# Mamba layers: the depthwise convolution's current-token tap with bias, and the skip product, moved from the Scalar engine to the Vector engine

A Trainium2 kernel in raw Bass, reviewed for correctness before it was run.

## The reference

~~~python
import numpy as np
import jax
import jax.numpy as jnp
def _softmax(x, axis=-1):
    return jax.nn.softmax(x, axis=axis)
def _gelu(x):
    return jax.nn.gelu(x, approximate=True)
def _silu(x):
    return jax.nn.silu(x)
def _sigmoid(x):
    return jax.nn.sigmoid(x)
def _layernorm(x, axis=-1, eps=1e-05):
    m = jnp.mean(x, axis=axis, keepdims=True)
    v = jnp.var(x, axis=axis, keepdims=True)
    return (x - m) / jnp.sqrt(v + eps)
def _scatter_add(tgt, idx, src, axis=0):
    return tgt.at[idx].add(src)
def _segment_sum(src, seg, n):
    return jax.ops.segment_sum(src, seg, n)
kernel_name = 'mk_sandwich_d1_jaxref_r4_4530ab'
def setup_inputs(seed: int=0):
    np.random.seed(seed)
    _w = jnp.asarray
    def _L0_attn_setup():
        import jax, jax.numpy as jnp
        import numpy as np
        from jax import lax
        B, L, D = (2, 256, 256)
        N_LAYER, D_STATE, D_CONV = (4, 16, 4)
        E = 2 * D
        DT_RANK = (D + 15) // 16
        EPS = 1e-05
        def rmsnorm(x, w):
            v = jnp.mean(jnp.square(x), axis=-1, keepdims=True)
            return x * lax.rsqrt(v + EPS) * w
        def mamba_mixer(x, ipw, cw, cb, xpw, dtw, dtb, A_log, Dp, opw):
            xz = jnp.einsum('bld,ed->ble', x, ipw)
            xi, z = jnp.split(xz, 2, axis=-1)
            xt = jnp.moveaxis(xi, 1, 2)
            xc = lax.conv_general_dilated(xt, cw[:, None, :], (1,), [(D_CONV - 1, 0)], feature_group_count=E, dimension_numbers=('NCH', 'OIH', 'NCH'))
            xc = jax.nn.silu(xc + cb[None, :, None])
            u = jnp.moveaxis(xc, 1, 2)
            xdb = jnp.einsum('ble,re->blr', u, xpw)
            dt_in, Bm, C = jnp.split(xdb, [DT_RANK, DT_RANK + D_STATE], axis=-1)
            dt = jax.nn.softplus(jnp.einsum('blr,er->ble', dt_in, dtw) + dtb)
            A = -jnp.exp(A_log)
            def step(h, inp):
                dt_t, B_t, C_t, u_t = inp
                dA = jnp.exp(dt_t[..., None] * A)
                h = dA * h + (dt_t * u_t)[..., None] * B_t[:, None, :]
                return (h, jnp.einsum('ben,bn->be', h, C_t))
            h0 = jnp.zeros((x.shape[0], E, D_STATE), x.dtype)
            xs = (jnp.moveaxis(dt, 1, 0), jnp.moveaxis(Bm, 1, 0), jnp.moveaxis(C, 1, 0), jnp.moveaxis(u, 1, 0))
            _, ys = lax.scan(step, h0, xs)
            y = jnp.moveaxis(ys, 0, 1) + u * Dp
            y = y * jax.nn.silu(z)
            return jnp.einsum('ble,de->bld', y, opw)
        key = jax.random.key(seed)
        ks = jax.random.split(key, 8)
        s = 0.02
        A_log = jnp.broadcast_to(jnp.log(jnp.arange(1, D_STATE + 1, dtype=jnp.float32)), (N_LAYER, E, D_STATE)) + 0.0
        return {'hidden_states': jax.random.normal(ks[0], (B, L, D), jnp.float32), 'in_proj_w': jax.random.normal(ks[1], (N_LAYER, 2 * E, D), jnp.float32) * s, 'conv_w': jax.random.normal(ks[2], (N_LAYER, E, D_CONV), jnp.float32) * 0.2, 'conv_b': jnp.zeros((N_LAYER, E), jnp.float32), 'x_proj_w': jax.random.normal(ks[3], (N_LAYER, DT_RANK + 2 * D_STATE, E), jnp.float32) * s, 'dt_proj_w': jax.random.normal(ks[4], (N_LAYER, E, DT_RANK), jnp.float32) * 0.1, 'dt_proj_b': jnp.full((N_LAYER, E), -4.6, jnp.float32), 'A_log': A_log, 'D_param': jnp.ones((N_LAYER, E), jnp.float32), 'out_proj_w': jax.random.normal(ks[5], (N_LAYER, D, E), jnp.float32) * s, 'norm_w': jnp.ones((N_LAYER, D), jnp.float32), 'norm_f_w': jnp.ones((D,), jnp.float32)}
    _L0_attn_in = _L0_attn_setup()
    def _L0_ffn_setup():
        import jax, jax.numpy as jnp
        import numpy as np
        D_IN, D_HID = (256, 1024)
        def _ternary(key, shape):
            return jax.random.randint(key, shape, -1, 2).astype(jnp.float32)
        def _tlin(x, w, s):
            return jnp.einsum('bsi,oi->bso', x, w) * s
        key = jax.random.key(seed)
        ks = jax.random.split(key, 12)
        inv = lambda fan: 1.0 / np.sqrt(fan).astype(np.float32)
        return {'x': jax.random.normal(ks[0], (4, 512, D_IN), dtype=jnp.float32), 'w1_w': _ternary(ks[1], (D_HID, D_IN)), 'w1_s': jax.random.uniform(ks[2], (D_HID,), dtype=jnp.float32) * inv(D_IN), 'w2_w': _ternary(ks[3], (D_HID, D_IN)), 'w2_s': jax.random.uniform(ks[4], (D_HID,), dtype=jnp.float32) * inv(D_IN), 'h1_w': _ternary(ks[5], (D_HID, D_HID)), 'h1_s': jax.random.uniform(ks[6], (D_HID,), dtype=jnp.float32) * inv(D_HID), 'h2_w': _ternary(ks[7], (D_HID, D_HID)), 'h2_s': jax.random.uniform(ks[8], (D_HID,), dtype=jnp.float32) * inv(D_HID), 'w3_w': _ternary(ks[9], (D_IN, D_HID)), 'w3_s': jax.random.uniform(ks[10], (D_IN,), dtype=jnp.float32) * inv(D_HID)}
    _L0_ffn_in = _L0_ffn_setup()
    _d = {'L0_attn_hidden_states': _L0_attn_in['hidden_states'], 'L0_attn_in_proj_w': _L0_attn_in['in_proj_w'], 'L0_attn_conv_w': _L0_attn_in['conv_w'], 'L0_attn_conv_b': _L0_attn_in['conv_b'], 'L0_attn_x_proj_w': _L0_attn_in['x_proj_w'], 'L0_attn_dt_proj_w': _L0_attn_in['dt_proj_w'], 'L0_attn_dt_proj_b': _L0_attn_in['dt_proj_b'], 'L0_attn_A_log': _L0_attn_in['A_log'], 'L0_attn_D_param': _L0_attn_in['D_param'], 'L0_attn_out_proj_w': _L0_attn_in['out_proj_w'], 'L0_attn_norm_w': _L0_attn_in['norm_w'], 'L0_attn_norm_f_w': _L0_attn_in['norm_f_w'], 'L0_ffn_w1_w': _L0_ffn_in['w1_w'], 'L0_ffn_w1_s': _L0_ffn_in['w1_s'], 'L0_ffn_w2_w': _L0_ffn_in['w2_w'], 'L0_ffn_w2_s': _L0_ffn_in['w2_s'], 'L0_ffn_h1_w': _L0_ffn_in['h1_w'], 'L0_ffn_h1_s': _L0_ffn_in['h1_s'], 'L0_ffn_h2_w': _L0_ffn_in['h2_w'], 'L0_ffn_h2_s': _L0_ffn_in['h2_s'], 'L0_ffn_w3_w': _L0_ffn_in['w3_w'], 'L0_ffn_w3_s': _L0_ffn_in['w3_s']}
    _x0 = _d['L0_attn_hidden_states']
    _d['L0_attn_hidden_states'] = jax.random.normal(jax.random.fold_in(jax.random.key(seed), 1), (4, 1024, 256), dtype=_x0.dtype)
    del _x0
    return _d
def reference(L0_attn_hidden_states, L0_attn_in_proj_w, L0_attn_conv_w, L0_attn_conv_b, L0_attn_x_proj_w, L0_attn_dt_proj_w, L0_attn_dt_proj_b, L0_attn_A_log, L0_attn_D_param, L0_attn_out_proj_w, L0_attn_norm_w, L0_attn_norm_f_w, L0_ffn_w1_w, L0_ffn_w1_s, L0_ffn_w2_w, L0_ffn_w2_s, L0_ffn_h1_w, L0_ffn_h1_s, L0_ffn_h2_w, L0_ffn_h2_s, L0_ffn_w3_w, L0_ffn_w3_s):
    def _L0_attn_ref(hidden_states, in_proj_w, conv_w, conv_b, x_proj_w, dt_proj_w, dt_proj_b, A_log, D_param, out_proj_w, norm_w, norm_f_w):
        import jax, jax.numpy as jnp
        import numpy as np
        from jax import lax
        B, L, D = (2, 256, 256)
        N_LAYER, D_STATE, D_CONV = (4, 16, 4)
        E = 2 * D
        DT_RANK = (D + 15) // 16
        EPS = 1e-05
        def rmsnorm(x, w):
            v = jnp.mean(jnp.square(x), axis=-1, keepdims=True)
            return x * lax.rsqrt(v + EPS) * w
        def mamba_mixer(x, ipw, cw, cb, xpw, dtw, dtb, A_log, Dp, opw):
            xz = jnp.einsum('bld,ed->ble', x, ipw)
            xi, z = jnp.split(xz, 2, axis=-1)
            xt = jnp.moveaxis(xi, 1, 2)
            xc = lax.conv_general_dilated(xt, cw[:, None, :], (1,), [(D_CONV - 1, 0)], feature_group_count=E, dimension_numbers=('NCH', 'OIH', 'NCH'))
            xc = jax.nn.silu(xc + cb[None, :, None])
            u = jnp.moveaxis(xc, 1, 2)
            xdb = jnp.einsum('ble,re->blr', u, xpw)
            dt_in, Bm, C = jnp.split(xdb, [DT_RANK, DT_RANK + D_STATE], axis=-1)
            dt = jax.nn.softplus(jnp.einsum('blr,er->ble', dt_in, dtw) + dtb)
            A = -jnp.exp(A_log)
            def step(h, inp):
                dt_t, B_t, C_t, u_t = inp
                dA = jnp.exp(dt_t[..., None] * A)
                h = dA * h + (dt_t * u_t)[..., None] * B_t[:, None, :]
                return (h, jnp.einsum('ben,bn->be', h, C_t))
            h0 = jnp.zeros((x.shape[0], E, D_STATE), x.dtype)
            xs = (jnp.moveaxis(dt, 1, 0), jnp.moveaxis(Bm, 1, 0), jnp.moveaxis(C, 1, 0), jnp.moveaxis(u, 1, 0))
            _, ys = lax.scan(step, h0, xs)
            y = jnp.moveaxis(ys, 0, 1) + u * Dp
            y = y * jax.nn.silu(z)
            return jnp.einsum('ble,de->bld', y, opw)
        h, residual = (hidden_states, None)
        for i in range(N_LAYER):
            residual = h if residual is None else h + residual
            hn = rmsnorm(residual, norm_w[i])
            h = mamba_mixer(hn, in_proj_w[i], conv_w[i], conv_b[i], x_proj_w[i], dt_proj_w[i], dt_proj_b[i], A_log[i], D_param[i], out_proj_w[i])
        return rmsnorm(h + residual, norm_f_w)
    def _L0_ffn_ref(x, w1_w, w1_s, w2_w, w2_s, h1_w, h1_s, h2_w, h2_s, w3_w, w3_s):
        import jax, jax.numpy as jnp
        import numpy as np
        D_IN, D_HID = (256, 1024)
        def _ternary(key, shape):
            return jax.random.randint(key, shape, -1, 2).astype(jnp.float32)
        def _tlin(x, w, s):
            return jnp.einsum('bsi,oi->bso', x, w) * s
        h = jax.nn.silu(_tlin(x, w1_w, w1_s)) * _tlin(x, w2_w, w2_s)
        h = jax.nn.gelu(_tlin(h, h1_w, h1_s), approximate=False)
        h = jax.nn.gelu(_tlin(h, h2_w, h2_s), approximate=False)
        return _tlin(h, w3_w, w3_s)
    x = L0_attn_hidden_states
    x = x + _layernorm(_L0_attn_ref(_layernorm(x, axis=-1), L0_attn_in_proj_w, L0_attn_conv_w, L0_attn_conv_b, L0_attn_x_proj_w, L0_attn_dt_proj_w, L0_attn_dt_proj_b, L0_attn_A_log, L0_attn_D_param, L0_attn_out_proj_w, L0_attn_norm_w, L0_attn_norm_f_w), axis=-1)
    x = x + _layernorm(_L0_ffn_ref(_layernorm(x, axis=-1), L0_ffn_w1_w, L0_ffn_w1_s, L0_ffn_w2_w, L0_ffn_w2_s, L0_ffn_h1_w, L0_ffn_h1_s, L0_ffn_h2_w, L0_ffn_h2_s, L0_ffn_w3_w, L0_ffn_w3_s), axis=-1)
    return x
_drawn_inputs = setup_inputs
def setup_inputs(seed=0):
    import zlib
    import numpy as np
    out = dict(_drawn_inputs(seed))
    spreads = {'L0_attn_conv_b': (0.0, 0.8),
     'L0_attn_dt_proj_b': (-4.599999904632568, 0.6),
     'L0_attn_D_param': (1.0, 0.6),
     'L0_attn_norm_w': (1.0, 0.6),
     'L0_attn_norm_f_w': (1.0, 0.2)}
    factors = {'L0_attn_in_proj_w': 7.322,
     'L0_attn_conv_w': 8.0,
     'L0_attn_x_proj_w': 8.0,
     'L0_attn_dt_proj_w': 8.0,
     'L0_attn_A_log': 8.0,
     'L0_attn_out_proj_w': 6.919}
    for name, (base, spread) in spreads.items():
        noise = np.random.default_rng([zlib.crc32(name.encode()), seed]).standard_normal(out[name].shape)
        drawn = base * np.exp(spread * noise) if base else spread * noise
        out[name] = jnp.asarray(drawn.astype(out[name].dtype))
    for name, factor in factors.items():
        out[name] = (out[name] * factor).astype(out[name].dtype)
    return out
~~~

## The kernel before

This version passed the check below.

Parts that the change does not touch are left out, as marked.

~~~python
from contextlib import ExitStack
import concourse.bass as bass
from concourse import mybir
ALU = mybir.AluOpType
ACT = mybir.ActivationFunctionType
F32 = mybir.dt.float32
F32R = mybir.dt.float32r
I32 = mybir.dt.int32
P = 128
BATCH, LENGTH, DIM = 4, 1024, 256
LAYERS, STATES, TAPS = 4, 16, 4
INNER = 2 * DIM
RANK = DIM // 16
HIDDEN = 1024
EPS = 1e-5
TOK = 512
NT = TOK // P
DC = DIM // P
EC = INNER // P
HC = HIDDEN // P
HALVES = LENGTH // TOK
GROUP = 4
NG = STATES // GROUP
STEPS = NG * EC
BC = 2 * STATES
POOL_STEPS = {7: 9, 12: 14, 14: 15}
PAIR = 2
ROUNDS = BATCH * LAYERS
PER_PAIR = PAIR * LAYERS
SLOTS = ROUNDS + (BATCH // PAIR) * PAIR
V_NORM = 0
V_CONV = V_NORM + DC
V_CBIAS = V_CONV + EC * TAPS
V_DTBIAS = V_CBIAS + EC
V_SKIP = V_DTBIAS + EC
V_ALL = V_SKIP + EC
def past(count):
    return not isinstance(count, int) or count > 0
def await_hc(engine, hc_made, hc_pool_made, unit, steps):
    by_pool = sum(k < steps for k in POOL_STEPS)
    for made, count, per_unit in ((hc_made, steps - by_pool, STEPS - len(POOL_STEPS)),
                                  (hc_pool_made, by_pool, len(POOL_STEPS))):
        total = per_unit * unit + count
        if past(total):
            engine.wait_ge(made, total)
def slot_of(rnd):
    return rnd + PAIR * (rnd // PER_PAIR)
def layer_of(rnd):
    return (rnd % PER_PAIR) // PAIR
# ... lines 50 to 58 left out
def normalise_input(nc, x, residual, weights, exact):
# ... lines 60 to 66 left out
    RING = 3
    with ExitStack() as ctx:
        def sb(name, shape):
            return ctx.enter_context(nc.sbuf_tensor(name, shape, F32))
        def sem(name):
            return ctx.enter_context(nc.semaphore(name))
# ... lines 73 to 80 left out
        rounded = [ctx.enter_context(nc.sbuf_tensor(f"pre_rounded{i}", [P, cols], F32R)) for i in range(2)]
# ... lines 82 to 84 left out
        exact_sb = ctx.enter_context(nc.sbuf_tensor("pre_exact", [1, 1], I32))
        lost_all = ctx.enter_context(nc.psum_tensor("pre_lost_all", [P, TOK], F32))
# ... lines 87 to 133 left out
        def _(act):
# ... lines 135 to 145 left out
            for i in range(len(chunks)):
# ... lines 147 to 151 left out
                if i >= 2:
                    act.wait_ge(diff_made, i - 1)
                act.activation(rounded[i % 2][:], wt[i % RING][:], ACT.Copy).then_inc(rounded_made, 1)
                if i >= 1:
                    add_up(i - 1)
# ... lines 157 to 159 left out
            act.wait_ge(lost_made, len(chunks))
            act.activation(lost[:], lost[:], ACT.Copy, accum_out=lost_sum[:]).then_inc(lost_made, 1)
        @block.vector
        def _(dve):
            dve.memset(ones[:], 1.0).then_inc(ones_made, 1)
            for u in range(units):
# ... lines 166 to 173 left out
                if u >= 2:
                    dve.wait_ge(root_done, u - 1)
                dve.tensor_scalar(var[h][:], moments[h][:, :, 1], EPS, None, ALU.add).then_inc(var_done, 1)
                dve.wait_ge(root_done, u + 1)
                dve.reciprocal(rstd[h][:], root[h][:]).then_inc(rstd_done, 1)
# ... lines 179 to 181 left out
                for t in range(NT):
                    dve.tensor_scalar(yout[h][:, t, :], xin[h][:, t, :], moments[h][:, t, 0:1],
                                      rstd[h][:, t:t + 1], ALU.subtract, ALU.mult).then_inc(y_done, 1)
            dve.wait_ge(lost_all_made, 1)
            dve.tensor_scalar(exact_sb[:], lost_all[0:1, 0:1], 0.0, None, ALU.is_equal).then_inc(exact_made, 1)
def mamba_layers(nc, residual, w_in, w_x, w_dt, w_out, vectors, a_log):
    with ExitStack() as ctx:
        def sb(name, shape):
            return ctx.enter_context(nc.sbuf_tensor(name, shape, F32))
        def sem(name):
            return ctx.enter_context(nc.semaphore(name))
# ... lines 193 to 226 left out
        ysum = [ctx.enter_context(nc.psum_tensor(f"ysum{c}", [P, TOK], F32)) for c in range(EC)]
        pq = [ctx.enter_context(nc.psum_tensor(f"pq{i}", [P, TOK], F32)) for i in range(2)]
        pp = [ctx.enter_context(nc.psum_tensor(f"pp{i}", [P, TOK], F32)) for i in range(2)]
# ... lines 230 to 239 left out
        bct_made, dtin_made, xb_made = sem("bct_made"), sem("dtin_made"), sem("xb_made")
        abs_made, e_made, ln_made, skip_made = sem("abs_made"), sem("e_made"), sem("ln_made"), sem("skip_made")
        decay_made, b_made, c_made, ygT_made = sem("decay_made"), sem("b_made"), sem("c_made"), sem("ygT_made")
        start_set, scan_done, hlast_saved, hc_made = sem("start_set"), sem("scan_done"), sem("hlast_saved"), sem("hc_made")
        conv_done, rest_steps, rest_made = sem("conv_done"), sem("rest_steps"), sem("rest_made")
        dt_made = sem("dt_made")
        yg_made, r_made = sem("yg_made"), sem("r_made")
        rs_made, lead_made = sem("rs_made"), sem("lead_made")
# ... lines 248 to 250 left out
        def _(sp):
            def load_prep_weights(j):
# ... lines 253 to 261 left out
                if past(v):
                    sp.wait_ge(skip_made, EC * (v + 1))
                sp.dma_start(vec[:], vectors[lay]).then_inc(vec_loaded, 16)
            def load_alog(j):
                if past(j):
# ... lines 267 to 314 left out
        def _(pe):
            def norm_transposes(j, h):
                v = 2 * j + h
                pe.wait_ge(hn_made, NT * (v + 1))
                for c in range(DC):
                    if past(v - 1):
                        pe.wait_ge(r_made, 2 * (v - 2) + c + 1)
                    elif past(v):
                        pe.wait_ge(xb_made, EC * (v - 1) + 2 + c + 1)
                    for t in range(NT):
                        i = pe.transpose(pp[c][:, t * P:(t + 1) * P], r_a[:, t, c * P:(c + 1) * P], ident[:])
                    i.then_inc(hnT_full, 1)
            def in_projection_x(j, h, tiles):
                v = 2 * j + h
                pe.wait_ge(hnT_made, DC * (v + 1))
                pe.wait_ge(win_loaded, 16 * (j + 1))
                for c in tiles:
                    if c >= 2:
                        pe.wait_ge(xi_made, 2 * (EC * v + c - 2 + 1))
                    for k in range(DC):
                        i = pe.matmul(pp[c % 2][:], win[:, k, c * P:(c + 1) * P], hnT[:, k, :],
                                      start=(k == 0), stop=(k == DC - 1))
                    i.then_inc(xi_full, 1)
            def in_projection_z(j, h, tiles):
                v = 2 * j + h
                for t in tiles:
                    if t < 2:
                        pe.wait_ge(xi_made, 2 * (EC * v + t + 2 + 1))
                    else:
                        pe.wait_ge(z_made, 2 * v + t - 2 + 1)
                    for k in range(DC):
                        i = pe.matmul(pp[t % 2][:], hnT[:, k, t * P:(t + 1) * P], win[:, k, INNER:2 * INNER],
                                      start=(k == 0), stop=(k == DC - 1))
                    i.then_inc(z_full, 1)
            def bc_projection(j, h):
                v = 2 * j + h
                pe.wait_ge(gate_made, 3 * v + 3)
                for t in range(NT):
                    for c in range(EC):
                        i = pe.matmul(pp[1][:, t * BC:(t + 1) * BC], uu[:, c, t * P:(t + 1) * P], wx[:, c, RANK:],
                                      start=(c == 0), stop=(c == EC - 1))
                i.then_inc(bct_full, 1)
            def dtin_projection(j, h):
                v = 2 * j + h
                pe.wait_ge(u_made, v + 1)
                pe.wait_ge(wx_loaded, 32 * (j + 1))
                pe.wait_ge(gate_made, 3 * v + 2)
                for c in range(EC):
                    i = pe.matmul(pp[0][0:RANK, :], wx[:, c, 0:RANK], uu[:, c, :], start=(c == 0), stop=(c == EC - 1))
                i.then_inc(dtin_full, 1)
            def dt_projection(j, h, tiles):
                v = 2 * j + h
                pe.wait_ge(dtin_made, v + 1)
                for c in tiles:
                    if c == 1:
                        pe.wait_ge(bct_made, v + 1)
                    if c >= 2:
                        pe.wait_ge(xb_made, EC * v + c - 2 + 1)
                    pe.matmul(pp[c % 2][:], wdt[:, c * P:(c + 1) * P], dtin[:], start=True,
                              stop=True).then_inc(dt_full, 1)
            def spread(v, h, g, i):
                n = i % GROUP
                col = (STATES if i >= GROUP else 0) + GROUP * g + n
                if i < 2:
                    if past(STATES * v + GROUP * g):
# ... lines 380 to 386 left out
                for t in range(NT):
                    ins = pe.transpose(pq[i % 2][:, t * P:(t + 1) * P],
                                       bct[h][:, t, col:col + 1].to_broadcast([P, P]), ident[:])
                ins.then_inc(bc_full, 1)
            def sum_states(u, k):
                g, c = k // EC, k % EC
                if g == 0:
                    if past(u):
                        pe.wait_ge(yg_made, EC * (u - 1) + c + 1)
                    pe.wait_ge(skip_made, EC * (u + 1))
                    for t in range(NT):
                        pe.matmul(ysum[c][:, t * P:(t + 1) * P], skip[:, c, t * P:(t + 1) * P], ident[:],
                                  is_transpose=True, start=(t == 0), stop=False, skip_group_check=True)
                await_hc(pe, hc_made, hc_pool_made, u, k + 1)
# ... lines 401 to 406 left out
            def back_transposes(w, c, last=False):
# ... lines 408 to 414 left out
                for t in range(NT):
                    i = pe.transpose(pp[c % 2][:, t * P:(t + 1) * P], yg[c % 2][:, t, :], ident[:])
                i.then_inc(back_full, 1)
            def out_projection(j, h):
# ... lines 419 to 421 left out
                for i2 in range(2):
                    for t in range(2):
                        for c in range(EC):
                            tok = (2 * i2 + t) * P
                            i = pe.matmul(pp[i2][:, t * DIM:(t + 1) * DIM], ygT[:, c, tok:tok + P], wout[:, c, :],
                                          start=(c == 0), stop=(c == EC - 1))
                    i.then_inc(out_full, 1)
# ... lines 429 to 488 left out
        def _(act):
# ... lines 490 to 498 left out
            def normalise(j, h):
                v = 2 * j + h
                act.wait_ge(rs_made, 3 * (v + 1))
                for t in range(NT):
                    act.activation(r_a[:, t, :], r_a[:, t, :], ACT.Copy, scale=rs[:, t:t + 1]).then_inc(hn_made, 1)
            def take_hnT(j, h):
                v = 2 * j + h
                act.wait_ge(vec_loaded, 16 * (j + 1))
                if past(v):
                    act.wait_ge(z_full, NT * v)
                for c in range(DC):
                    act.wait_ge(hnT_full, DC * v + c + 1)
                    act.activation(hnT[:, c, :], pp[c][:], ACT.Copy,
                                   scale=vec[:, V_NORM + c:V_NORM + c + 1]).then_inc(hnT_made, 1)
            def take_xi(j, h, tiles):
                v = 2 * j + h
                act.wait_ge(lead_made, v + 1)
                if past(v):
                    act.wait_ge(rest_made, 2 * v)
                for c in tiles:
                    act.wait_ge(xi_full, EC * v + c + 1)
                    act.activation(xi[:, c, TAPS - 1:], pp[c % 2][:], ACT.Copy).then_inc(xi_made, 1)
                    tap = V_CONV + c * TAPS + TAPS - 1
                    act.activation(cv[:, c, :], pp[c % 2][:], ACT.Identity, scale=vec[:, tap:tap + 1],
                                   bias=vec[:, V_CBIAS + c:V_CBIAS + c + 1]).then_inc(xi_made, 1)
            def take_z(j, h):
                v = 2 * j + h
                if past(v - 1):
                    act.wait_ge(yg_made, EC * (v - 1))
                for t in range(2):
                    act.wait_ge(z_full, NT * v + t + 1)
                    act.activation(gate[h][:, t, :], pp[t % 2][:], ACT.Copy).then_inc(z_made, 1)
            def silus(j, h):
                v = 2 * j + h
                act.wait_ge(conv_done, EC * (TAPS - 1) * (v + 1))
                if past(v):
                    act.wait_ge(dtu_made, EC * v)
                    act.wait_ge(skip_made, EC * v)
                    act.wait_ge(bct_full, v)
                act.activation(uu[:], cv[:], ACT.Silu).then_inc(u_made, 1)
                act.wait_ge(z_made, 2 * (v + 1))
                act.activation(gate[h][:, 0:2, :], gate[h][:, 0:2, :], ACT.Silu).then_inc(gate_made, 1)
                for t in range(2, NT):
                    act.wait_ge(z_full, NT * v + t + 1)
                    act.activation(gate[h][:, t, :], pp[t % 2][:], ACT.Silu).then_inc(gate_made, 1)
                act.preload_act_table_set("natural_log_exp_and_others")
            def take_bct(j, h):
                v = 2 * j + h
                act.wait_ge(bct_full, v + 1)
                if past(v - 1):
                    act.wait_ge(c_made, STATES * (v - 1))
                act.activation(bct[h][:].rearrange("p t r -> p (t r)"), pp[1][:, 0:NT * BC],
                               ACT.Copy).then_inc(bct_made, 1)
            def take_dtin(j, h):
                v = 2 * j + h
                act.wait_ge(dtin_full, v + 1)
                if past(v):
                    act.wait_ge(dt_full, EC * v)
                act.activation(dtin[:], pp[0][0:RANK, :], ACT.Copy).then_inc(dtin_made, 1)
            def take_dt(j, h, tiles):
                v = 2 * j + h
                act.wait_ge(u_made, v + 1)
                for c in tiles:
                    act.wait_ge(dt_full, EC * v + c + 1)
                    act.activation(cv[:, c, :], pp[c % 2][:], ACT.Identity,
                                   bias=vec[:, V_DTBIAS + c:V_DTBIAS + c + 1]).then_inc(xb_made, 1)
            def softplus_exp(j, h):
                v = 2 * j + h
                act.wait_ge(xb_made, EC * (v + 1))
                if past(v - 1):
                    act.wait_ge(inject_made, STEPS * (v - 1))
                act.activation(dtu[h][:], cv[:], ACT.Abs).then_inc(abs_made, 1)
                act.wait_ge(abs_made, v + 1)
                act.activation(dtu[h][:], dtu[h][:], ACT.Exp, scale=-1.0).then_inc(e_made, 1)
            def softplus_ln(j, h):
                v = 2 * j + h
                act.wait_ge(e_made, v + 1)
                if past(v - 1):
                    act.wait_ge(decay_made, GROUP * STEPS * (v - 1))
                    act.wait_ge(dtu_made, EC * (v - 1))
                act.activation(dt[h][:], dtu[h][:], ACT.Ln, bias=1.0).then_inc(ln_made, 1)
            def skips(j, h):
                v = 2 * j + h
                act.wait_ge(dt_made, 2 * (v + 1))
                act.wait_ge(u_made, v + 1)
                for c in range(EC):
                    act.activation(skip[:, c, :], uu[:, c, :], ACT.Copy,
                                   scale=vec[:, V_SKIP + c:V_SKIP + c + 1]).then_inc(skip_made, 1)
            def make_aneg(j):
                u = 2 * j
                act.wait_ge(alog_loaded, 16 * (j + 1))
                if past(u):
                    act.wait_ge(decay_made, GROUP * STEPS * u)
                act.activation(aexp[:], alog[:], ACT.Exp).then_inc(aneg_made, 1)
                act.wait_ge(aneg_made, 2 * j + 1)
                act.activation(aneg[:], aexp[:], ACT.Copy, scale=-1.0).then_inc(aneg_made, 1)
                act.wait_ge(aneg_made, 2 * j + 2)
            def decays(u, h, k):
                g, c = k // EC, k % EC
                if k == 0 or k == 2:
                    act.wait_ge(dt_made, 2 * u + k // 2 + 1)
                if past(STEPS * u + k - 1):
                    act.wait_ge(scan_done, STEPS * u + k - 1)
                for n in range(GROUP):
                    col = c * STATES + g * GROUP + n
                    act.activation(decay[k % 2][:, n, 1:], dt[h][:, c, :], ACT.Exp,
                                   scale=aneg[:, col:col + 1]).then_inc(decay_made, 1)
            def take_spread(v, g, i):
                act.wait_ge(bc_full, 2 * STATES * v + 2 * GROUP * g + i + 1)
                n = i % GROUP
                done = STEPS * v + EC * (g - 1)
                if i < GROUP:
                    if past(done):
                        act.wait_ge(inject_made, done)
                    act.activation(b_all[g % 2][:, n, :], pq[i % 2][:], ACT.Copy).then_inc(b_made, 1)
                else:
                    if past(done):
                        await_hc(act, hc_made, hc_pool_made, v if g > 0 else v - 1, EC * (g - 1) if g > 0 else STEPS - EC)
                    act.activation(c_all[g % 2][:, n, :], pq[i % 2][:], ACT.Copy).then_inc(c_made, 1)
            def take_back(w, c):
                act.wait_ge(back_full, EC * w + c + 1)
                if past(w):
                    act.wait_ge(out_full, 2 * w)
                act.activation(ygT[:, c, :], pp[c % 2][:], ACT.Copy).then_inc(ygT_made, 1)
            def stage(j, h, first=False, last=False):
                u = 2 * j + h
                jv, hv = j + h, 1 - h
                for k in range(STEPS):
# ... lines 627 to 640 left out
                    if not last:
# ... lines 642 to 654 left out
                            silus(jv, hv)
                        if k == 9:
                            take_dtin(jv, hv)
                        if k == 10:
                            take_bct(jv, hv)
                            take_dt(jv, hv, (0, 1))
                        if k == 11:
                            take_dt(jv, hv, (2, 3))
                        if k == 12:
                            softplus_exp(jv, hv)
                        if k == 13:
                            softplus_ln(jv, hv)
                        if k == 15:
                            skips(jv, hv)
                    if k == 15:
                        take_back(u, 0)
            act.preload_act_table_set("natural_log_exp_and_others")
            act.wait_ge(ident_made, 6)
            act.activation(ln_one[:], zeros[:, 0, 0:1], ACT.Ln, bias=1.0).then_inc(ln_one_made, 1)
            square_sums(0, 0)
            normalise(0, 0)
            take_hnT(0, 0)
            take_xi(0, 0, range(EC))
            take_z(0, 0)
            silus(0, 0)
            take_dtin(0, 0)
            take_bct(0, 0)
            take_dt(0, 0, range(EC))
            softplus_exp(0, 0)
            softplus_ln(0, 0)
            skips(0, 0)
            for i in range(2 * GROUP):
                take_spread(0, 0, i)
            make_aneg(0)
            decays(0, 0, 0)
            stage(0, 0, first=True)
            stage(0, 1)
            with act.Fori(1, ROUNDS - 1) as j:
                stage(j, 0)
                stage(j, 1)
            stage(ROUNDS - 1, 0)
            stage(ROUNDS - 1, 1, last=True)
            for c in range(1, EC):
                take_back(2 * ROUNDS - 1, c)
        @block.vector
        def _(dve):
            def convolve(j, h, pair):
                v = 2 * j + h
                done = EC * (TAPS - 1) * v + 2 * (TAPS - 1) * pair
                for tap in range(TAPS - 1):
                    for c in (2 * pair, 2 * pair + 1):
                        if tap == 0:
                            dve.wait_ge(xi_made, 2 * (EC * v + c + 1))
                        else:
                            dve.wait_ge(conv_done, done + 2 * (tap - 1) + c - 2 * pair + 1)
                        col = V_CONV + c * TAPS + tap
                        dve.scalar_tensor_tensor(out=cv[:, c, :], in0=xi[:, c, tap:tap + TOK],
                                                 scalar=vec[:, col:col + 1], in1=cv[:, c, :],
                                                 op0=ALU.mult, op1=ALU.add).then_inc(conv_done, 1)
            def softplus_rest(j, h):
                v = 2 * j + h
                dve.wait_ge(e_made, v + 1)
                if past(v):
                    dve.wait_ge(ysum_done, STEPS * (v - 1) + EC)
                dve.tensor_scalar(skip[:], dtu[h][:], 1.0, None, ALU.add).then_inc(rest_steps, 1)
                dve.wait_ge(rest_steps, 2 * v + 1)
                dve.scalar_tensor_tensor(out=skip[:], in0=skip[:], scalar=1.0, in1=dtu[h][:],
                                         op0=ALU.subtract, op1=ALU.subtract).then_inc(rest_steps, 1)
            def softplus_sum(j, h):
                v = 2 * j + h
                dve.wait_ge(rest_steps, 2 * v + 2)
                for i in range(2):
                    cs = slice(2 * i, 2 * i + 2)
                    dve.scalar_tensor_tensor(out=skip[:, cs, :], in0=cv[:, cs, :], scalar=0.0, in1=skip[:, cs, :],
                                             op0=ALU.max, op1=ALU.subtract).then_inc(rest_made, 1)
                    dve.wait_ge(rest_made, 2 * v + i + 1)
                    dve.wait_ge(ln_made, v + 1)
                    dve.scalar_tensor_tensor(out=dt[h][:, cs, :], in0=dt[h][:, cs, :], scalar=ln_one[:, 0:1],
                                             in1=skip[:, cs, :], op0=ALU.subtract, op1=ALU.add).then_inc(dt_made, 1)
            def set_start(j, h, k):
                u = 2 * j + h
                g, c = k // EC, k % EC
                if past(STEPS * u + k - EC + 1):
                    dve.wait_ge(scan_done, STEPS * u + k - EC + 1)
                if h == 1:
                    dve.wait_ge(hlast_saved, STEPS * j + k + 1)
                    start = hlast[:, c * STATES + g * GROUP:c * STATES + (g + 1) * GROUP]
                else:
                    start = zeros[:].rearrange("p c t -> p (c t)")[:, 0:GROUP]
                dve.tensor_copy(hx[c][:, :, 0], start).then_inc(start_set, 1)
            def recur(j, h, k, last=False):
                u = 2 * j + h
# ... lines 747 to 751 left out
                dve.tensor_tensor_scan(whole, decay[k % 2][:].rearrange("p n t -> p (n t)"), whole, 0.0,
                                       ALU.mult, ALU.add).then_inc(scan_done, 1)
                if k < STEPS - 1:
                    set_start(j, h, k + 1)
# ... lines 756 to 766 left out
                dve.wait_ge(c_made, STATES * u + GROUP * (g + 1))
                dve.tensor_tensor(hx[c][:, :, 1:], hx[c][:, :, 1:], c_all[g % 2][:], ALU.mult).then_inc(hc_made, 1)
            def gate_output(w, h, c):
                dve.wait_ge(ysum_done, STEPS * w + (NG - 1) * EC + c + 1)
# ... lines 771 to 773 left out
                dve.tensor_tensor(yg[c % 2][:], ysum[c][:].rearrange("p (t e) -> p t e", e=P),
                                  gate[h][:, :, c * P:(c + 1) * P], ALU.mult).then_inc(yg_made, 1)
            def add_residual(j, h):
                w = 2 * j + h
                dve.wait_ge(rc_loaded, 16 * (w + 1))
                for i in range(2):
                    dve.wait_ge(out_full, 2 * w + i + 1)
                    part = r_c[:, 2 * i:2 * i + 2, :]
                    dve.tensor_tensor(part, part, pp[i][:].rearrange("p (t d) -> p t d", d=DIM),
                                      ALU.add).then_inc(r_made, 1)
            def stage(j, h, first=False, last=False):
                u = 2 * j + h
                jv, hv = j + h, 1 - h
                for k in range(STEPS):
                    recur(j, h, k, last)
                    if k < 2 and not first:
                        gate_output(u - 1, 1 - h, k + 2)
                    if k == 3 and not first:
                        add_residual(j + h - 1, 1 - h)
                    if not last:
                        if k == 6:
                            convolve(jv, hv, 0)
                        if k == 7:
                            convolve(jv, hv, 1)
                        if k == 13:
                            softplus_rest(jv, hv)
                        if k == 14:
                            softplus_sum(jv, hv)
                    if k >= 14:
                        gate_output(u, h, k - 14)
            dve.wait_ge(ident_made, 8)
            set_start(0, 0, 0)
            convolve(0, 0, 0)
            convolve(0, 0, 1)
            softplus_rest(0, 0)
            dve.wait_ge(ln_one_made, 1)
            softplus_sum(0, 0)
            stage(0, 0, first=True)
            stage(0, 1)
            with dve.Fori(1, ROUNDS - 1) as j:
                stage(j, 0)
                stage(j, 1)
            stage(ROUNDS - 1, 0)
            stage(ROUNDS - 1, 1, last=True)
            gate_output(2 * ROUNDS - 1, 1, 2)
            gate_output(2 * ROUNDS - 1, 1, 3)
            add_residual(ROUNDS - 1, 1)
        @block.gpsimd
        def _(pool):
            def root_mean_square(j, h):
                v = 2 * j + h
                pool.wait_ge(sq_made, NT * (v + 1))
                if past(v):
                    pool.wait_ge(hn_made, NT * v)
                pool.tensor_tensor(msq[:], sq[:], per_dim[:], ALU.mult).then_inc(rs_made, 1)
                pool.wait_ge(rs_made, 3 * v + 1)
                pool.tensor_tensor(msq[:], msq[:], eps[:], ALU.add).then_inc(rs_made, 1)
                pool.wait_ge(rs_made, 3 * v + 2)
                pool.tensor_tensor(rs[:], msq[:], neg_half[:], ALU.pow).then_inc(rs_made, 1)
            def lead(j, h):
                v = 2 * j + h
                if past(v):
                    pool.wait_ge(conv_done, EC * (TAPS - 1) * v)
                before = xi[:, :, TOK:TOK + TAPS - 1] if h == 1 else zeros[:]
                pool.tensor_tensor(xi[:, :, 0:TAPS - 1], before, zeros[:], ALU.add).then_inc(lead_made, 1)
            def make_dtu(v, h, c):
                pool.wait_ge(dt_made, 2 * v + c // 2 + 1)
                pool.wait_ge(u_made, v + 1)
                pool.tensor_tensor(dtu[h][:, c, :], dt[h][:, c, :], uu[:, c, :], ALU.mult).then_inc(dtu_made, 1)
            def inject(u, h, k):
                g, c = k // EC, k % EC
                if g == 0:
                    make_dtu(u, h, c)
                    pool.wait_ge(dtu_made, EC * u + c + 1)
                pool.wait_ge(b_made, STATES * u + GROUP * (g + 1))
                if past(STEPS * u + k - EC + 1):
                    pool.wait_ge(ysum_done, STEPS * u + k - EC + 1)
                pool.tensor_tensor(hx[c][:, :, 1:], dtu[h][:, c:c + 1, :].to_broadcast([P, GROUP, TOK]), b_all[g % 2][:],
                                   ALU.mult).then_inc(inject_made, 1)
            def multiply_c(j, h, k):
                u = 2 * j + h
# ... lines 855 to 859 left out
                pool.tensor_tensor(hx[c][:, :, 1:], hx[c][:, :, 1:], c_all[g % 2][:],
                                   ALU.mult).then_inc(hc_pool_made, 1)
            def stage(j, h, first=False, last=False):
                u = 2 * j + h
# ... lines 864 to 887 left out
def feed_forward(nc, x, residual, exact, norm_f, w1, w2, h1, h2, w3, scales, w3_scale, out):
    units = BATCH * HALVES
    LN_ATT, LN_IN, LN_OUT = range(3)
    GATE, UP, MID1, MID2 = range(4)
    with ExitStack() as ctx:
        def sb(name, shape):
            return ctx.enter_context(nc.sbuf_tensor(name, shape, F32))
        def psum(name):
            return ctx.enter_context(nc.psum_tensor(name, [P, TOK], F32))
        def sem(name):
            return ctx.enter_context(nc.semaphore(name))
# ... lines 899 to 910 left out
        def operands(split):
            n, dtype, kind = (2, F32R, "split") if split else (1, F32, "whole")
            with ExitStack() as place:
                def tile(name, shape):
                    return place.enter_context(nc.sbuf_tensor(f"f_{name}_{kind}", shape, dtype))
# ... lines 916 to 919 left out
        exact_sb = ctx.enter_context(nc.sbuf_tensor("f_exact_sb", [1, 1], I32))
# ... lines 921 to 1076 left out
        def _(act):
# ... lines 1078 to 1085 left out
            def take_yT(u, split):
# ... lines 1087 to 1089 left out
                for c in range(DC):
                    act.wait_ge(yT_full, DC * u + c + 1)
                    act.activation(yT[:, 0, c, :], pt[c][:], ACT.Copy).then_inc(yT_made, 1)
            def await_raw(u, layer, o):
                if o >= 4:
# ... lines 1095 to 1099 left out
            def high(u, layer, o):
                hidden = by_program[True][2]
                act.wait_ge(chunk_made[layer], HC * u + o + 1)
                act.activation(hidden[layer][:, 0, o, :], raw[o % 4][:],
                               ACT.Copy).then_inc(high_made[layer], 1)
            def layer_outputs(u, layer, split):
                full = (gate_full, mid1_full, mid2_full)[layer]
                func = ACT.Silu if layer == 0 else ACT.Gelu
                scales = (GATE, MID1, MID2)[layer]
                for o in range(HC):
# ... lines 1110 to 1112 left out
                    tile = pm[2 * o % 4] if layer == 0 else pm[o % 4]
                    act.activation(chunk(layer, o, split), tile[:], func, scale=sc_sb[:, scales, o:o + 1]).then_inc(
                        silu_made if layer == 0 else chunk_made[layer], 1)
                    if split and o >= 1:
# ... lines 1117 to 1145 left out
        def _(dve):
            def moments(u, which, src):
# ... lines 1148 to 1153 left out
                dve.wait_ge(mom_made[which], NT * (u + 1))
                dve.tensor_scalar(var[which][:], mom[which][:, :, 1], EPS, None, ALU.add).then_inc(var_made[which], 1)
            def normalise(u, which, src, dst, done):
                dve.wait_ge(rstd_made[which], u + 1)
                for t in range(NT):
                    dve.tensor_scalar(dst[:, t, :], src[:, t, :], mom[which][:, t, 0:1], rstd[which][:, t:t + 1],
                                      ALU.subtract, ALU.mult).then_inc(done, 1)
            def scale_att(u):
                dve.wait_ge(rms_made, u + 1)
                for t in range(NT):
                    dve.scalar_tensor_tensor(out=r_in[:, t, :], in0=r_in[:, t, :], scalar=rms[:, t:t + 1],
                                             in1=nf_sb[:], op0=ALU.mult, op1=ALU.mult).then_inc(att_scaled, 1)
                dve.wait_ge(att_scaled, NT * (u + 1))
                moments(u, LN_ATT, r_in)
            def make_x1(u):
                normalise(u, LN_ATT, r_in, r_in, att_normed)
                dve.wait_ge(att_normed, NT * (u + 1))
                dve.wait_ge(x_loaded, 16 * (u + 1))
                dve.tensor_tensor(x1_next[:], x_in[:], r_in[:], ALU.add).then_inc(x1_made, 1)
                dve.wait_ge(x1_made, u + 1)
                moments(u, LN_IN, x1_next)
# ... lines 1175 to 1187 left out
            def gated(u, split):
                for o in range(HC):
# ... lines 1190 to 1192 left out
                    dve.scalar_tensor_tensor(out=tile, in0=pm[(2 * o + 1) % 4][:], scalar=sc_sb[:, UP, o:o + 1],
                                             in1=tile, op0=ALU.mult, op1=ALU.mult).then_inc(chunk_made[0], 1)
                    if split and o >= 1:
                        low(u, 0, o - 1)
                if split:
                    low(u, 0, HC - 1)
            def scale_out(u):
                if past(u):
                    dve.wait_ge(out_stored, 16 * u)
                for half in range(2):
                    dve.wait_ge(o_full, 2 * u + half + 1)
                    dve.tensor_tensor(o_sb[:, 2 * half:2 * half + 2, :],
                                      po[half][:].rearrange("p (t d) -> p t d", d=DIM),
                                      s3_sb[:].rearrange("p (a d) -> p a d", a=1).to_broadcast([P, 2, DIM]),
                                      ALU.mult).then_inc(o_scaled, 1)
                dve.wait_ge(o_scaled, 2 * (u + 1))
                moments(u, LN_OUT, o_sb)
            def add_out(u):
                normalise(u, LN_OUT, o_sb, o_sb, o_normed)
                dve.wait_ge(o_normed, NT * (u + 1))
                dve.tensor_tensor(o_sb[:], o_sb[:], x1[:], ALU.add).then_inc(o_made, 1)
            def move_x1(u):
                if past(u):
# ... lines 1216 to 1257 left out
        def _(pool):
# ... lines 1259 to 1266 left out
            def root_mean_square(u):
                pool.wait_ge(sq_made, NT * (u + 1))
                if past(u):
                    pool.wait_ge(rms_made, u)
                    pool.wait_ge(att_scaled, NT * u)
                pool.tensor_tensor(msq[:], sq[:], per_dim[:], ALU.mult).then_inc(msq_made, 1)
                pool.wait_ge(msq_made, 2 * u + 1)
                pool.tensor_tensor(msq[:], msq[:], eps[:], ALU.add).then_inc(msq_made, 1)
                pool.wait_ge(msq_made, 2 * u + 2)
                pool.tensor_tensor(rms[:], msq[:], neg_half[:], ALU.pow).then_inc(rms_made, 1)
# ... lines 1277 to 1296 left out
def build(nc, x, w_in, w_x, w_dt, w_out, vectors, a_log, norm_f, w1, w2, h1, h2, w3, scales, w3_scale, out):
    residual = nc.dram_tensor("residual", [SLOTS * LENGTH, DIM], F32).ap()
    exact = nc.dram_tensor("exact", [1, 1], I32).ap()
# ... lines 1300 to 1305 left out
def kernel(**inputs):
# ... lines 1307 to 1326 left out
    aps = {k: nc.dram_tensor(f"{k}_dram", v.shape, F32, kind="ExternalInput").ap() for k, v in arrays.items()}
    out = nc.dram_tensor("out_dram", (BATCH * LENGTH, DIM), F32, kind="ExternalOutput").ap()
# ... lines 1329 to 1332 left out
~~~

## The change

The Scalar engine's load in `mamba_layers` is to be cut. `take_xi` now only copies the projected tile into `xi`. The Vector engine starts each convolution itself with one `tensor_scalar` (last tap times `xi`, plus bias) and then adds the three older taps. The product `uu * D` also moves to the Vector engine, one call per channel chunk at slot 15 of each stage, and the counts of `xi_made` and `conv_done` are rescaled to match.

~~~diff
--- before.py
+++ after.py
@@ -33,8 +33,9 @@
 V_CBIAS = V_CONV + EC * TAPS
 V_DTBIAS = V_CBIAS + EC
 V_SKIP = V_DTBIAS + EC
 V_ALL = V_SKIP + EC
+SKIP_SLOT = 15
 def past(count):
     return not isinstance(count, int) or count > 0
 def await_hc(engine, hc_made, hc_pool_made, unit, steps):
     by_pool = sum(k < steps for k in POOL_STEPS)
@@ -329,18 +330,18 @@
                 pe.wait_ge(hnT_made, DC * (v + 1))
                 pe.wait_ge(win_loaded, 16 * (j + 1))
                 for c in tiles:
                     if c >= 2:
-                        pe.wait_ge(xi_made, 2 * (EC * v + c - 2 + 1))
+                        pe.wait_ge(xi_made, EC * v + c - 2 + 1)
                     for k in range(DC):
                         i = pe.matmul(pp[c % 2][:], win[:, k, c * P:(c + 1) * P], hnT[:, k, :],
                                       start=(k == 0), stop=(k == DC - 1))
                     i.then_inc(xi_full, 1)
             def in_projection_z(j, h, tiles):
                 v = 2 * j + h
                 for t in tiles:
                     if t < 2:
-                        pe.wait_ge(xi_made, 2 * (EC * v + t + 2 + 1))
+                        pe.wait_ge(xi_made, EC * v + t + 2 + 1)
                     else:
                         pe.wait_ge(z_made, 2 * v + t - 2 + 1)
                     for k in range(DC):
                         i = pe.matmul(pp[t % 2][:], hnT[:, k, t * P:(t + 1) * P], win[:, k, INNER:2 * INNER],
@@ -512,16 +513,11 @@
                                    scale=vec[:, V_NORM + c:V_NORM + c + 1]).then_inc(hnT_made, 1)
             def take_xi(j, h, tiles):
                 v = 2 * j + h
                 act.wait_ge(lead_made, v + 1)
-                if past(v):
-                    act.wait_ge(rest_made, 2 * v)
                 for c in tiles:
                     act.wait_ge(xi_full, EC * v + c + 1)
                     act.activation(xi[:, c, TAPS - 1:], pp[c % 2][:], ACT.Copy).then_inc(xi_made, 1)
-                    tap = V_CONV + c * TAPS + TAPS - 1
-                    act.activation(cv[:, c, :], pp[c % 2][:], ACT.Identity, scale=vec[:, tap:tap + 1],
-                                   bias=vec[:, V_CBIAS + c:V_CBIAS + c + 1]).then_inc(xi_made, 1)
             def take_z(j, h):
                 v = 2 * j + h
                 if past(v - 1):
                     act.wait_ge(yg_made, EC * (v - 1))
@@ -529,9 +525,9 @@
                     act.wait_ge(z_full, NT * v + t + 1)
                     act.activation(gate[h][:, t, :], pp[t % 2][:], ACT.Copy).then_inc(z_made, 1)
             def silus(j, h):
                 v = 2 * j + h
-                act.wait_ge(conv_done, EC * (TAPS - 1) * (v + 1))
+                act.wait_ge(conv_done, EC * TAPS * (v + 1))
                 if past(v):
                     act.wait_ge(dtu_made, EC * v)
                     act.wait_ge(skip_made, EC * v)
                     act.wait_ge(bct_full, v)
@@ -576,15 +572,8 @@
                 if past(v - 1):
                     act.wait_ge(decay_made, GROUP * STEPS * (v - 1))
                     act.wait_ge(dtu_made, EC * (v - 1))
                 act.activation(dt[h][:], dtu[h][:], ACT.Ln, bias=1.0).then_inc(ln_made, 1)
-            def skips(j, h):
-                v = 2 * j + h
-                act.wait_ge(dt_made, 2 * (v + 1))
-                act.wait_ge(u_made, v + 1)
-                for c in range(EC):
-                    act.activation(skip[:, c, :], uu[:, c, :], ACT.Copy,
-                                   scale=vec[:, V_SKIP + c:V_SKIP + c + 1]).then_inc(skip_made, 1)
             def make_aneg(j):
                 u = 2 * j
                 act.wait_ge(alog_loaded, 16 * (j + 1))
                 if past(u):
@@ -663,10 +652,8 @@
                         if k == 12:
                             softplus_exp(jv, hv)
                         if k == 13:
                             softplus_ln(jv, hv)
-                        if k == 15:
-                            skips(jv, hv)
                     if k == 15:
                         take_back(u, 0)
             act.preload_act_table_set("natural_log_exp_and_others")
             act.wait_ge(ident_made, 6)
@@ -681,9 +668,8 @@
             take_bct(0, 0)
             take_dt(0, 0, range(EC))
             softplus_exp(0, 0)
             softplus_ln(0, 0)
-            skips(0, 0)
             for i in range(2 * GROUP):
                 take_spread(0, 0, i)
             make_aneg(0)
             decays(0, 0, 0)
@@ -699,19 +685,25 @@
         @block.vector
         def _(dve):
             def convolve(j, h, pair):
                 v = 2 * j + h
-                done = EC * (TAPS - 1) * v + 2 * (TAPS - 1) * pair
-                for tap in range(TAPS - 1):
+                done = EC * TAPS * v + 2 * TAPS * pair
+                if past(v):
+                    dve.wait_ge(rest_made, 2 * v)
+                for back in range(TAPS):
+                    tap = TAPS - 1 - back
                     for c in (2 * pair, 2 * pair + 1):
-                        if tap == 0:
-                            dve.wait_ge(xi_made, 2 * (EC * v + c + 1))
+                        col = V_CONV + c * TAPS + tap
+                        read = xi[:, c, tap:tap + TOK]
+                        if back == 0:
+                            dve.wait_ge(xi_made, EC * v + c + 1)
+                            dve.tensor_scalar(cv[:, c, :], read, vec[:, col:col + 1],
+                                              vec[:, V_CBIAS + c:V_CBIAS + c + 1], ALU.mult,
+                                              ALU.add).then_inc(conv_done, 1)
                         else:
-                            dve.wait_ge(conv_done, done + 2 * (tap - 1) + c - 2 * pair + 1)
-                        col = V_CONV + c * TAPS + tap
-                        dve.scalar_tensor_tensor(out=cv[:, c, :], in0=xi[:, c, tap:tap + TOK],
-                                                 scalar=vec[:, col:col + 1], in1=cv[:, c, :],
-                                                 op0=ALU.mult, op1=ALU.add).then_inc(conv_done, 1)
+                            dve.wait_ge(conv_done, done + 2 * (back - 1) + c - 2 * pair + 1)
+                            dve.scalar_tensor_tensor(out=cv[:, c, :], in0=read, scalar=vec[:, col:col + 1],
+                                                     in1=cv[:, c, :], op0=ALU.mult, op1=ALU.add).then_inc(conv_done, 1)
             def softplus_rest(j, h):
                 v = 2 * j + h
                 dve.wait_ge(e_made, v + 1)
                 if past(v):
@@ -730,8 +722,14 @@
                     dve.wait_ge(rest_made, 2 * v + i + 1)
                     dve.wait_ge(ln_made, v + 1)
                     dve.scalar_tensor_tensor(out=dt[h][:, cs, :], in0=dt[h][:, cs, :], scalar=ln_one[:, 0:1],
                                              in1=skip[:, cs, :], op0=ALU.subtract, op1=ALU.add).then_inc(dt_made, 1)
+            def skips(j, h):
+                v = 2 * j + h
+                dve.wait_ge(dt_made, 2 * (v + 1))
+                for c in range(EC):
+                    dve.tensor_scalar(skip[:, c, :], uu[:, c, :], vec[:, V_SKIP + c:V_SKIP + c + 1], None,
+                                      ALU.mult).then_inc(skip_made, 1)
             def set_start(j, h, k):
                 u = 2 * j + h
                 g, c = k // EC, k % EC
                 if past(STEPS * u + k - EC + 1):
@@ -798,8 +796,10 @@
                         if k == 13:
                             softplus_rest(jv, hv)
                         if k == 14:
                             softplus_sum(jv, hv)
+                        if k == SKIP_SLOT:
+                            skips(jv, hv)
                     if k >= 14:
                         gate_output(u, h, k - 14)
             dve.wait_ge(ident_made, 8)
             set_start(0, 0, 0)
@@ -807,8 +807,9 @@
             convolve(0, 0, 1)
             softplus_rest(0, 0)
             dve.wait_ge(ln_one_made, 1)
             softplus_sum(0, 0)
+            skips(0, 0)
             stage(0, 0, first=True)
             stage(0, 1)
             with dve.Fori(1, ROUNDS - 1) as j:
                 stage(j, 0)
@@ -832,9 +833,9 @@
                 pool.tensor_tensor(rs[:], msq[:], neg_half[:], ALU.pow).then_inc(rs_made, 1)
             def lead(j, h):
                 v = 2 * j + h
                 if past(v):
-                    pool.wait_ge(conv_done, EC * (TAPS - 1) * v)
+                    pool.wait_ge(conv_done, EC * TAPS * v)
                 before = xi[:, :, TOK:TOK + TAPS - 1] if h == 1 else zeros[:]
                 pool.tensor_tensor(xi[:, :, 0:TAPS - 1], before, zeros[:], ALU.add).then_inc(lead_made, 1)
             def make_dtu(v, h, c):
                 pool.wait_ge(dt_made, 2 * v + c // 2 + 1)
~~~

## The check

The check is the build for the chip, then a run in the instruction-level simulator with its race detector on. The run must end, and the outputs must be finite and agree with the reference within bounds. The ways it can end:

A. it passes
B. a data race: two accesses to the same memory (SBUF, PSUM or DRAM) that nothing orders, a PSUM bank conflict among them
C. a semaphore race: a wait that different increments can meet, or an increment or clear that is not ordered with a wait and can change what the wait sees
D. deadlock or hang: instructions wait on each other for ever, whether the build finds the cycle, the simulator stops, or the run times out
E. NaN or inf turns up in an output or on the way
F. wrong values: finite, but they differ from the reference by more than the check allows
G. a read of memory that was never written or still holds another tile's data, or an access out of bounds
H. the build refuses the kernel: no space, an operand or instruction that the hardware rules do not allow, or a check of the builder such as low-precision accumulation
I. the chip stops the program with an error

## The review, before the run

Let v be the unit being prepared; it is prepared during stage u = v - 1.

**`xi_made` (ACT).** It now rises by EC = 4 per unit, where it rose by 8.
- PE reuse of `pp` in the x projection waits for `EC * v + c - 2 + 1`, which is the copy of tile c-2. That copy is now the only reader of the bank.
- The z projection waits for `EC * v + t + 2 + 1`, which is tile 2 or 3 in the same bank.
- `convolve` waits for `EC * v + c + 1`. All three are right.

**`conv_done` (DVE).** It rises by 4 taps × 4 chunks = 16 per unit.
- With `done = EC * TAPS * v + 2 * TAPS * pair`, pair 1 starts at 16v + 8.
- At back = 1 the waits are done+1 and done+2, at back = 3 done+5 and done+6. Each names the previous write of the same chunk.
- `silus` waits for 16(v+1) and `lead` for 16v. Both were rescaled.

**`cv`.**
- The first write is now on DVE. The last DVE reader of the old contents is the max step of `softplus_sum`, which raises `rest_made`. `dve.wait_ge(rest_made, 2 * v)` covers it.
- ACT's older accesses (`take_dt` writes, the Abs read) precede the `e_made` that DVE awaited in `softplus_rest`.
- `take_dt` of the new unit follows `u_made`, hence `conv_done`.

**`xi`.**
- Dropping the `rest_made` wait from `take_xi` is safe, because that wait guarded only `cv`.
- Overwriting `xi` is guarded by `lead_made`, and `lead` itself waits for the previous unit's convolution.
- The lead columns reach DVE through ACT's wait and then `xi_made`.

**`skip`.**
- It is scratch in the softplus. Its last scratch read raises `dt_made`, and `skips` waits for `2 * (v + 1)`, i.e. both halves.
- PE waits for `skip_made` at `EC * (u + 1)`.
- The next scratch write waits for `ysum_done` at `STEPS * (v - 1) + EC`, after all four transposing reads.

**`uu`.**
- The explicit `u_made` wait is gone from `skips`; this is the least trusted place.
- The chain holds. ACT's `take_dt` waits for `u_made`, `softplus_exp` waits for those `xb_made`, `e_made` follows, and DVE waits for `e_made` and `ln_made` before raising `dt_made`.
- The next overwrite in `silus` still waits for `skip_made` at `EC * v`.

**`vec`.**
- The reload waits for `skip_made`.
- DVE's tap and bias reads come earlier on the same engine, and their completion also reaches `skip_made` through ACT's wait on `conv_done`. ACT's norm and dt-bias reads come before `e_made`.
- The load reaches DVE through ACT's `vec_loaded` wait and `xi_made`, as it already did for the other taps.

**Waits that ACT lost.** ACT no longer waits for both `dt_made` halves in `skips`.
- `decays` waits on its own at k = 0 and k = 2.
- Rewriting `dtu` and `dt` is guarded by `inject_made`, `decay_made` and `dtu_made`, which come after the softplus reads.

**Deadlock.**
- `skips` at k = 15 waits only for DVE's own k = 14 work.
- PE needs `skip_made` for unit u+1 only in `sum_states(u + 1, 0)`, after DVE has left stage u. `silus` needs the unit made one stage earlier.
- The SP wait before the `vec` load is met slightly later (after scan 15). That load feeds preparation in the following stage, so no cycle appears.
- The prologue calls `skips(0, 0)` on DVE before `stage`, and both old ACT calls are gone. There are 4 increments per unit over 32 units with one producer each, so no ambiguous wait.

**Operands.** Both scalar pointers are [P, 1] fp32, the same form as the `tensor_scalar` calls in the normalisation. The Trainium skill's VectorE page requires two such scalars to share a dtype, and they do. Input and output are separate tensors, all start at partition 0, and no memory is added.

**Values.** Tap 3 reads `xi[:, c, 3:515]`, exactly what ACT copied, and the column indices are unchanged. Only the fp32 summation order and one rounding differ.

**Remaining doubt.** A stale count could sit in an unshown line, but every use visible is consistent.

A 93%, B 2%, C 1%, D 2%, E 0.3%, F 1%, G 0.3%, H 0.3%, I 0.1%.

Forecast: A.

## The result

The version passed the check.

## Which parts matter

Each of these was run through the same check:

- the change without its part at lines 342 to 517 (from `pe.wait_ge(xi_made, 2 * (EC * v + t + 2 + 1))`) of the kernel before: deadlocked ("DeadlockException: Deadlock detected! / simulate(): machine quiescent with 49 timeline(s) still parked — deadlock: /   core 0 I-12943: parked on DeviceAcquire { device: Engine { engine: Activation, component: WAIT_STAGE }, role: OTHER, parts: DeviceParts { mask: 65535, mode: 0 } }")
- the change without its part at lines 521 to 586 (from `tap = V_CONV + c * TAPS + TAPS - 1`) of the kernel before: failed with a data race ("RaceCondition: Single-core race (core 0) / WRITE(cv) without proper synchronization with prior op WRITE(cv) which is Activation instruction #55, but this WRITE is only synchronized with Activation instructions through #54. / Prior Instruction I-4420 : ACT Activation out=[dt.float32@cv_set:[[2048, 128], [1, 512]]] in=[dt.float32@pp0_set:[[512, 128], [1, 512]], dt.float32@vec_set+18:[[30, 128], [1, 1]], dt.float32@vec_set+5:[[30, 128], [1, 1]], 0] func=ActivationFunctionType.Identity  update:S[xi_made]++1")

## Why

The change moves two pieces of arithmetic to the Vector engine. It holds because each semaphore whose rate changed was rescaled at every use printed, and because each wait that was moved or dropped is, as far as the printed lines show, covered by others.

**`xi_made`, 8 per unit to 4.** Each tile of `take_xi` now raises it once. PE's `pe.wait_ge(xi_made, EC * v + t + 2 + 1)` asks for 3 and 4 in unit 0, which four copies reach.

The run with lines 342 to 517 left out restores `2 * (EC * v + t + 2 + 1)`. In unit 0 at t = 0 that is 6.
- In ACT's code order `take_xi(0, 0)` comes first and gives 4. `take_z(0, 0)` follows and waits for `z_full`. The next increments of `xi_made` belong to unit 1, in a later `take_xi`.
- PE would raise that `z_full` only after its wait for 6.

So PE waits on an increment that ACT makes later, and ACT waits on PE. The tool reports a deadlock with a parked Activation entry. The same run restores ACT's `rest_made` wait, but `past(v)` skips it in unit 0, so that wait is not what closes this cycle.

**Who writes `cv` first.** `convolve` now writes it with `tensor_scalar` after `dve.wait_ge(xi_made, EC * v + c + 1)`.

The run with lines 521 to 586 left out puts ACT's `cv` write back, with its own `xi_made` increment. For c = 0 in unit 0 DVE then waits for 1, which is the copy alone; ACT's `cv` write is increment 2.

The tool says the same: two writes of `cv`, synchronised through Activation #54 but not #55. Instruction #55 reads `vec_set+18` and `vec_set+5`, which are `V_CBIAS` (2 + 16) and `V_CONV + 3`, so it is chunk 0. That run also restores the old `silus` count and ACT's definition of `skips`, whose calls stay removed, but the reported race needs only the `cv` write.

**`conv_done`, 12 per unit to 16.** `silus` waits for `EC * TAPS * (v + 1)` and `lead` for `EC * TAPS * v`.

Had `lead` kept 12v, its own wait would ask in unit 1 only for pair 0's 8 increments and 4 of pair 1's. That count leaves out two taps of pair 1, which read `xi[:, c, 1:513]` and `xi[:, c, 0:512]` and overlap the columns 0 to 2 that `lead` writes. Not run.

**Older contents of `cv`.** The wait on `rest_made` moved from `take_xi` to `convolve`. It covers the max step of `softplus_sum`. ACT's last accesses come before `e_made`, which DVE awaited in `softplus_rest`.

**`skips` without its `u_made` wait.** DVE waits for `dt_made`, which it raises itself after `dve.wait_ge(ln_made, v + 1)`. ACT reaches that `Ln` only after `act.wait_ge(u_made, v + 1)` in `take_dt`. So `uu` is finished. The next write of `uu` waits for `skip_made` at `EC * v`.

**`skip`.** Waiting for both `dt_made` halves ends its use as scratch. The next scratch write waits for `ysum_done` at `STEPS * (v - 1) + EC`, after the four chunks are transposed.

**Not settled.** No run leaves out the `skips` move, the new `rest_made` wait, or the `lead` or `silus` count alone. PE's and SP's calling order is largely left out, so freedom from deadlock there rests on the pass. The rounding margin and the time gained are not shown.

## On a chip

A simulator pass leaves the chip's rounding and timing open. The page "ScalarE: Activation LUTs" of the Trainium skill says ACT's scale and bias are one fused multiply-add with a single rounding, while the new `tensor_scalar` names a multiply and an add whose rounding on the chip is not shown. The skill's SBUF page says a `tensor_scalar` whose operands meet the conditions can enter a two-port mode, in which it and a GpSimd instruction exclude each other, the later one to issue being blocked; that would change speed, and its size here is not shown.

## The review in hindsight

The forecast was right. The deciding step was recounting `xi_made` at 4 and `conv_done` at 16 per unit, then checking every printed wait against them. The two runs with a part left out fail at a wrong `xi_made` count (6 wanted, 4 given) and at a second writer of `cv`, both on the ground that the review covered under `xi_made` and `cv`.

It named `uu` without the `u_made` wait as the least trusted place and closed it with a full chain. The pass, with the race detector on and that wait absent, agrees with the chain; no run breaks a link of it.

One step was looser than it sounds: "PE needs `skip_made` for unit u+1 only in `sum_states(u + 1, 0)`, after DVE has left stage u". DVE raises `skip_made` in slot 15, before that slot's `gate_output`, and PE's calling order is in left-out lines. The pass shows that no cycle arises, but the printed lines do not prove the sentence.

## What to carry to other kernels

When a change alters how often a semaphore rises per trip, recompute every wait on it with real numbers for the first trips, until each wait behind a guard such as `past(v)` has been counted: a stale doubled count here asked for 6 where 4 came, and the kernel deadlocked. When the first write of a buffer moves to another engine, check that the old writer is gone and that the new writer's wait covers every earlier access; with the old write left in, the wait reached only the instruction before it and the simulator reported a race. Before a wait is dropped, the chain of other waits that is to imply it has to be written out and checked link by link.
